# A change to a kernel

A Trainium2 kernel in raw Bass. Each change is traced through the code before it is run; then its result is given, and at the end why.

## The inputs

From the reference program:

~~~python
kernel_name = 'mk_cond_resid_d2_seqx_r8_bca9c8'
~~~

The reference program's inputs, by name, type and shape:

~~~text
x: float32 [64, 32, 512]
itok_B_6_15: int32 [64]
itok_B_0_23: int32 [64]
L0_cond_base_weight: float32 [512, 512]
L0_cond_base_bias: float32 [512]
L0_cond_lora_A_w: float32 [32, 16, 512]
L0_cond_lora_B_w: float32 [32, 512, 16]
L1_cond_W: float32 [512, 512]
L1_cond_b: float32 [512]
L1_cond_lora_As: float32 [32, 512, 16]
L1_cond_lora_Bs: float32 [32, 16, 512]
~~~

## The kernel

This version passes the check below.

~~~python
from contextlib import ExitStack
import concourse.bass as bass
from concourse import mybir
F32 = mybir.dt.float32
F32R = mybir.dt.float32r
I32 = mybir.dt.int32
U32 = mybir.dt.uint32
ALU = mybir.AluOpType
P = 128
BATCHES, SEQ, FEATURES = 64, 32, 512
ADAPTERS, RANK = 32, 16
TOKENS = BATCHES * SEQ
SLICES = FEATURES // P
CHUNK = 512
CHUNKS = TOKENS // CHUNK
GROUP_BATCHES = P // RANK
GROUP = GROUP_BATCHES * SEQ
GROUPS = CHUNK // GROUP
CHUNK_BATCHES = CHUNK // SEQ
LAYERS = 2
LORA_SCALE = (1.0, 2.0)
DMA = 16
HI, LO = 0, 1
PASSES = ((HI, HI), (HI, LO), (LO, HI))
def lora_layers_kernel(nc, xT, ids, ids_by_row, w, bias, lora_a, lora_b, outT):
    with ExitStack() as ctx:
        def sb(name, shape, dt=F32):
            return ctx.enter_context(nc.sbuf_tensor(name, shape, dt))
        def psum(name, shape):
            return ctx.enter_context(nc.psum_tensor(name, shape, F32))
        def sem(name):
            return ctx.enter_context(nc.semaphore(name))
        def pair(make, name, *args):
            return [make(f"{name}{n}", *args) for n in range(2)]
        def parts(name, shape):
            return [[sb(f"{name}{n}_{part}", shape, F32R) for part in ("hi", "lo")] for n in range(2)]
        x = sb("x_all", [P, SLICES, TOKENS])
        x_parts = parts("x", [P, SLICES, CHUNK])
        w_raw = pair(sb, "w_raw", [P, SLICES, FEATURES])
        w_parts = parts("w", [P, SLICES, SLICES, P])
        bias_sb = sb("bias_sb", [P, LAYERS * SLICES])
        a_raw = pair(sb, "a_raw", [P, CHUNK_BATCHES, SLICES, RANK])
        a_parts = parts("a", [P, SLICES, CHUNK_BATCHES, RANK])
        b_raw = pair(sb, "b_raw", [P, CHUNKS * GROUPS, FEATURES])
        b_parts = parts("b", [P, GROUPS, FEATURES])
        h_masked = sb("h_masked", [P, GROUPS, GROUP])
        h_parts = [sb(f"h_{part}", [P, GROUPS, GROUP], F32R) for part in ("hi", "lo")]
        own_batch = sb("own_batch", [P, GROUP_BATCHES, SEQ])
        ids_sb = sb("ids_sb", [1, LAYERS * BATCHES], I32)
        ids_row_sb = sb("ids_row_sb", [P, LAYERS * CHUNKS * GROUPS], I32)
        partition = sb("partition", [P, 1], I32)
        rank_row = sb("rank_row", [P, 1], I32)
        rank_row_f = sb("rank_row_f", [P, 1])
        b_index = sb("b_index", [P, LAYERS * CHUNKS * GROUPS], U32)
        out_bank = [psum(f"out_bank{m}", [P, CHUNK]) for m in range(SLICES)]
        h_bank = [psum(f"h_bank{g}", [P, GROUP]) for g in range(GROUPS)]
        ids_landed = sem("ids_landed")
        ids_row_landed = sem("ids_row_landed")
        bias_landed = sem("bias_landed")
        w0_landed = [sem(f"w0_landed{k}") for k in range(SLICES)]
        w1_landed = sem("w1_landed")
        x0_landed = [sem(f"x0_landed{k}") for k in range(SLICES)]
        x1_landed = sem("x_chunk1_landed")
        x_rest_landed = sem("x_rest_landed")
        a_landed = pair(sem, "a_landed")
        b_first_landed = pair(sem, "b_first_landed")
        b_rest_landed = pair(sem, "b_rest_landed")
        stored = sem("stored")
        index_steps = sem("index_steps")
        mask_steps = sem("mask_steps")
        w_hi = pair(sem, "w_hi")
        w_lo = pair(sem, "w_lo")
        x_hi = pair(sem, "x_hi")
        x_lo = pair(sem, "x_lo")
        a_hi = pair(sem, "a_hi")
        a_lo = pair(sem, "a_lo")
        b_hi = pair(sem, "b_hi")
        b_lo = pair(sem, "b_lo")
        h_mask_done = sem("h_mask_done")
        h_hi = sem("h_hi")
        h_lo = sem("h_lo")
        bank_evicted = sem("bank_evicted")
        h_ready = sem("h_ready")
        bank_ready = sem("bank_ready")
        xT_v = xT.rearrange("(p k) t -> p k t", k=SLICES)
        outT_v = outT.rearrange("(p k) t -> p k t", k=SLICES)
        w_v = [v.rearrange("(p k) m q -> p k (m q)", k=SLICES) for v in w]
        def chunk_of(c):
            return bass.ds(c * CHUNK, CHUNK)
        def f32(ap):
            return ap.bitcast(F32)
        block = ctx.enter_context(nc.Block())
        @block.sync
        def _(sp):
            for k in range(SLICES):
                sp.dma_start(w_raw[0][:, k, :], w_v[0][:, k, :]).then_inc(w0_landed[k], DMA)
                sp.dma_start(x[:, k, 0:CHUNK], xT_v[:, k, 0:CHUNK]).then_inc(x0_landed[k], DMA)
            sp.wait_ge(ids_landed, DMA)
            id_regs = [sp.alloc_register(f"adapter_id{b}") for b in range(CHUNK_BATCHES)]
            def gather_a(s, n, c):
                sp.load(id_regs, ids_sb[0:1, bass.ds(n * BATCHES + c * CHUNK_BATCHES, CHUNK_BATCHES)])
                for b in range(CHUNK_BATCHES):
                    adapter = sp.snap(id_regs[b], min_val=0, max_val=ADAPTERS - 1)
                    sp.dma_start(a_raw[s][:, b, :, :].rearrange("p k r -> p (k r)"),
                                 lora_a[n][bass.ds(adapter, 1)].rearrange("a p e -> (a p) e")
                                 ).then_inc(a_landed[s], DMA)
            gather_a(0, 0, 0)
            gather_a(1, 0, 1)
            with sp.Fori(0, CHUNKS - 2) as j:
                sp.wait_ge(a_lo[0], j + 1)
                gather_a(0, 1, j)
                sp.wait_ge(a_lo[1], j + 1)
                gather_a(1, 0, j + 2)
            sp.wait_ge(a_lo[0], CHUNKS - 1)
            gather_a(0, 1, CHUNKS - 2)
            sp.wait_ge(a_lo[1], CHUNKS - 1)
            gather_a(1, 1, CHUNKS - 1)
        @block.gpsimd
        def _(pool):
            pool.iota(partition[:], pattern=[[0, 1]], base=0, channel_multiplier=1).then_inc(index_steps, 1)
            pool.dma_start(ids_row_sb[:], ids_by_row).then_inc(ids_row_landed, DMA)
            pool.memset(own_batch[:], 1.0).then_inc(mask_steps, 1)
            pool.wait_ge(index_steps, 4)
            def gather_b(n, g, landed):
                col = n * CHUNKS * GROUPS + g
                pool.indirect_dma_start(
                    out=b_raw[n][:, g, :], out_offset=None, in_=lora_b[n],
                    in_offset=bass.IndirectOffsetOnAxis(ap=b_index[:, col:col + 1], axis=0),
                ).then_inc(landed, DMA)
            for g in range(GROUPS):
                gather_b(0, g, b_first_landed[0])
            pool.wait_ge(mask_steps, 1)
            pool.affine_select(out=own_batch[:], in_=own_batch[:], compare_op=ALU.is_ge, fill=0.0, base=0,
                               pattern=[[-RANK, GROUP_BATCHES], [0, SEQ]],
                               channel_multiplier=1).then_inc(mask_steps, 1)
            pool.wait_ge(mask_steps, 2)
            pool.affine_select(out=own_batch[:], in_=own_batch[:], compare_op=ALU.is_ge, fill=0.0,
                               base=RANK - 1, pattern=[[RANK, GROUP_BATCHES], [0, SEQ]],
                               channel_multiplier=-1).then_inc(mask_steps, 1)
            pool.wait_ge(x0_landed[SLICES - 1], DMA)
            pool.dma_start(x[:, :, CHUNK:2 * CHUNK], xT_v[:, :, CHUNK:2 * CHUNK]).then_inc(x1_landed, DMA)
            for g in range(GROUPS, CHUNKS * GROUPS):
                gather_b(0, g, b_rest_landed[0])
            pool.dma_start(w_raw[1][:], w_v[1]).then_inc(w1_landed, DMA)
            for g in range(GROUPS):
                gather_b(1, g, b_first_landed[1])
            for c in range(2, CHUNKS):
                pool.dma_start(x[:, :, c * CHUNK:(c + 1) * CHUNK],
                               xT_v[:, :, c * CHUNK:(c + 1) * CHUNK]).then_inc(x_rest_landed, DMA)
            for g in range(GROUPS, CHUNKS * GROUPS):
                gather_b(1, g, b_rest_landed[1])
            def low_parts(s, n, c, phases_of_set):
                pool.wait_ge(a_hi[s], phases_of_set + 1)
                pool.tensor_tensor(a_parts[s][LO][:], a_raw[s][:].rearrange("p b k r -> p k b r"),
                                   f32(a_parts[s][HI][:]), ALU.subtract).then_inc(a_lo[s], 1)
                pool.wait_ge(b_hi[s], phases_of_set + 1)
                pool.tensor_tensor(b_parts[s][LO][:], b_raw[n][:, bass.ds(c * GROUPS, GROUPS), :],
                                   f32(b_parts[s][HI][:]), ALU.subtract).then_inc(b_lo[s], 1)
            low_parts(1, 0, 1, 0)
            with pool.Fori(0, CHUNKS - 2) as j:
                low_parts(0, 1, j, j + 1)
                low_parts(1, 0, j + 2, j + 1)
            low_parts(0, 1, CHUNKS - 2, CHUNKS - 1)
            low_parts(1, 1, CHUNKS - 1, CHUNKS - 1)
        @block.scalar
        def _(act):
            act.dma_start(ids_sb[:], ids).then_inc(ids_landed, DMA)
            act.dma_start(bias_sb[:], bias).then_inc(bias_landed, DMA)
            act.wait_ge(index_steps, 2)
            nc.scalar.copy(rank_row_f[:], rank_row[:]).then_inc(index_steps, 1)
            def x_high(s, c, k):
                nc.scalar.copy(x_parts[s][HI][:, k, :], x[:, k, chunk_of(c)]).then_inc(x_hi[s], 1)
            def a_high(s):
                nc.scalar.copy(a_parts[s][HI][:], a_raw[s][:].rearrange("p b k r -> p k b r")
                               ).then_inc(a_hi[s], 1)
            def b_high(s, n, c):
                nc.scalar.copy(b_parts[s][HI][:], b_raw[n][:, bass.ds(c * GROUPS, GROUPS), :]
                               ).then_inc(b_hi[s], 1)
            def prepare(s, n, c, q, phases_of_set):
                act.wait_ge(bank_ready, SLICES * (q - 1))
                for k in range(SLICES):
                    x_high(s, c, k)
                act.wait_ge(a_landed[s], DMA * CHUNK_BATCHES * (phases_of_set + 1))
                a_high(s)
                b_high(s, n, c)
            def h_high(q):
                for g in range(GROUPS):
                    act.wait_ge(h_mask_done, GROUPS * q + g + 1)
                    nc.scalar.copy(h_parts[HI][:, g, :], h_masked[:, g, :]).then_inc(h_hi, 1)
            def store(c, q):
                for m in range(SLICES):
                    act.wait_ge(bank_evicted, SLICES * q + m + 1)
                    act.dma_start(outT_v[:, m, chunk_of(c)], x[:, m, chunk_of(c)]).then_inc(stored, DMA)
            for k in range(SLICES):
                act.wait_ge(w0_landed[k], DMA)
                nc.scalar.copy(w_parts[0][HI][:, k, :, :], w_raw[0][:, k, :]).then_inc(w_hi[0], 1)
                act.wait_ge(x0_landed[k], DMA)
                x_high(0, 0, k)
            act.wait_ge(b_first_landed[0], DMA * GROUPS)
            b_high(0, 0, 0)
            act.wait_ge(a_landed[0], DMA * CHUNK_BATCHES)
            a_high(0)
            act.wait_ge(x1_landed, DMA)
            for k in range(SLICES):
                x_high(1, 1, k)
            h_high(0)
            act.wait_ge(a_landed[1], DMA * CHUNK_BATCHES)
            a_high(1)
            act.wait_ge(b_rest_landed[0], DMA * GROUPS * (CHUNKS - 1))
            b_high(1, 0, 1)
            act.wait_ge(w1_landed, DMA)
            for k in range(SLICES):
                nc.scalar.copy(w_parts[1][HI][:, k, :, :], w_raw[1][:, k, :]).then_inc(w_hi[1], 1)
            act.wait_ge(b_first_landed[1], DMA * GROUPS)
            def prepare_l1(j):
                act.wait_ge(bank_evicted, SLICES * (2 * j + 1))
                prepare(0, 1, j, 2 * j + 2, j + 1)
            prepare_l1(0)
            h_high(1)
            act.wait_ge(x_rest_landed, DMA * (CHUNKS - 2))
            act.wait_ge(b_rest_landed[1], DMA * GROUPS * (CHUNKS - 1))
            with act.Fori(0, CHUNKS - 2) as j:
                prepare(1, 0, j + 2, 2 * j + 3, j + 1)
                h_high(2 * j + 2)
                store(j, 2 * j + 2)
                prepare_l1(j + 1)
                h_high(2 * j + 3)
            act.wait_ge(bank_evicted, SLICES * (2 * CHUNKS - 2))
            prepare(1, 1, CHUNKS - 1, 2 * CHUNKS - 1, CHUNKS - 1)
            h_high(2 * CHUNKS - 2)
            store(CHUNKS - 2, 2 * CHUNKS - 2)
            h_high(2 * CHUNKS - 1)
            store(CHUNKS - 1, 2 * CHUNKS - 1)
            act.wait_ge(stored, DMA * SLICES * CHUNKS)
        @block.vector
        def _(dve):
            dve.wait_ge(index_steps, 1)
            dve.tensor_scalar(rank_row[:], partition[:], RANK - 1, None, ALU.bitwise_and
                              ).then_inc(index_steps, 1)
            dve.wait_ge(index_steps, 3)
            dve.wait_ge(ids_row_landed, DMA)
            dve.tensor_scalar(b_index[:], ids_row_sb[:], float(RANK), rank_row_f[:, 0:1], ALU.mult, ALU.add
                              ).then_inc(index_steps, 1)
            def w_low(n, k):
                dve.wait_ge(w_hi[n], k + 1)
                dve.tensor_tensor(w_parts[n][LO][:, k, :, :].rearrange("p m q -> p (m q)"),
                                  w_raw[n][:, k, :],
                                  f32(w_parts[n][HI][:, k, :, :]).rearrange("p m q -> p (m q)"),
                                  ALU.subtract).then_inc(w_lo[n], 1)
            def x_low(s, c, phases_of_set):
                for k in range(SLICES):
                    dve.wait_ge(x_hi[s], SLICES * phases_of_set + k + 1)
                    dve.tensor_tensor(x_parts[s][LO][:, k, :], x[:, k, chunk_of(c)],
                                      f32(x_parts[s][HI][:, k, :]), ALU.subtract).then_inc(x_lo[s], 1)
            def mask_and_low(n, q):
                for g in range(GROUPS):
                    dve.wait_ge(h_ready, GROUPS * q + g + 1)
                    dve.scalar_tensor_tensor(
                        out=h_masked[:, g, :], in0=h_bank[g][:], scalar=LORA_SCALE[n],
                        in1=own_batch[:].rearrange("p b s -> p (b s)"), op0=ALU.mult, op1=ALU.mult,
                    ).then_inc(h_mask_done, 1)
                for g in range(GROUPS):
                    dve.wait_ge(h_hi, GROUPS * q + g + 1)
                    dve.tensor_tensor(h_parts[LO][:, g, :], h_masked[:, g, :],
                                      f32(h_parts[HI][:, g, :]), ALU.subtract).then_inc(h_lo, 1)
            def evict(n, c, q):
                for m in range(SLICES):
                    dve.wait_ge(bank_ready, SLICES * q + m + 1)
                    col = n * SLICES + m
                    dve.scalar_tensor_tensor(
                        out=x[:, m, chunk_of(c)], in0=out_bank[m][:], scalar=bias_sb[:, col:col + 1],
                        in1=x[:, m, chunk_of(c)], op0=ALU.add, op1=ALU.add).then_inc(bank_evicted, 1)
            for k in range(SLICES):
                w_low(0, k)
                dve.wait_ge(x_hi[0], k + 1)
                dve.tensor_tensor(x_parts[0][LO][:, k, :], x[:, k, 0:CHUNK],
                                  f32(x_parts[0][HI][:, k, :]), ALU.subtract).then_inc(x_lo[0], 1)
            dve.wait_ge(b_hi[0], 1)
            dve.tensor_tensor(b_parts[0][LO][:], b_raw[0][:, 0:GROUPS, :], f32(b_parts[0][HI][:]),
                              ALU.subtract).then_inc(b_lo[0], 1)
            dve.wait_ge(a_hi[0], 1)
            dve.tensor_tensor(a_parts[0][LO][:], a_raw[0][:].rearrange("p b k r -> p k b r"),
                              f32(a_parts[0][HI][:]), ALU.subtract).then_inc(a_lo[0], 1)
            dve.wait_ge(mask_steps, 3)
            dve.wait_ge(bias_landed, DMA)
            x_low(1, 1, 0)
            mask_and_low(0, 0)
            evict(0, 0, 0)
            for k in range(SLICES):
                w_low(1, k)
            x_low(0, 0, 1)
            mask_and_low(0, 1)
            evict(0, 1, 1)
            with dve.Fori(0, CHUNKS - 2) as j:
                x_low(1, j + 2, j + 1)
                mask_and_low(1, 2 * j + 2)
                evict(1, j, 2 * j + 2)
                x_low(0, j + 1, j + 2)
                mask_and_low(0, 2 * j + 3)
                evict(0, j + 2, 2 * j + 3)
            x_low(1, CHUNKS - 1, CHUNKS - 1)
            mask_and_low(1, 2 * CHUNKS - 2)
            evict(1, CHUNKS - 2, 2 * CHUNKS - 2)
            mask_and_low(1, 2 * CHUNKS - 1)
            evict(1, CHUNKS - 1, 2 * CHUNKS - 1)
        @block.tensor
        def _(pe):
            def base(s, n, m, k, part_of_w, part_of_x, first):
                return nc.tensor.matmul(out_bank[m][:], w_parts[n][part_of_w][:, k, m, :],
                                        x_parts[s][part_of_x][:, k, :], start=first, stop=False)
            def lora_down(s, g):
                b0 = g * GROUP_BATCHES
                for k in range(SLICES):
                    for i, (part_of_a, part_of_x) in enumerate(PASSES):
                        last = nc.tensor.matmul(
                            h_bank[g][:],
                            a_parts[s][part_of_a][:, k, b0:b0 + GROUP_BATCHES, :].rearrange("p b r -> p (b r)"),
                            x_parts[s][part_of_x][:, k, g * GROUP:(g + 1) * GROUP],
                            start=(k == 0 and i == 0), stop=(k == SLICES - 1 and i == len(PASSES) - 1))
                last.then_inc(h_ready, 1)
            def lora_up(s, m):
                for g in range(GROUPS):
                    for i, (part_of_b, part_of_h) in enumerate(PASSES):
                        last = nc.tensor.matmul(
                            out_bank[m][:, g * GROUP:(g + 1) * GROUP],
                            b_parts[s][part_of_b][:, g, m * P:(m + 1) * P], h_parts[part_of_h][:, g, :],
                            start=False, stop=(g == GROUPS - 1 and i == len(PASSES) - 1))
                last.then_inc(bank_ready, 1)
            def phase(s, n, q, phases_of_set):
                for m in range(SLICES):
                    pe.wait_ge(bank_evicted, SLICES * (q - 1) + m + 1)
                    for k in range(SLICES):
                        if m == 0:
                            pe.wait_ge(x_lo[s], SLICES * phases_of_set + k + 1)
                        for i, (part_of_w, part_of_x) in enumerate(PASSES):
                            base(s, n, m, k, part_of_w, part_of_x, k == 0 and i == 0)
                    if m == 0:
                        pe.wait_ge(a_lo[s], phases_of_set + 1)
                        for g in range(GROUPS):
                            pe.wait_ge(h_mask_done, GROUPS * (q - 1) + g + 1)
                            lora_down(s, g)
                    if m == 1:
                        pe.wait_ge(b_lo[s], phases_of_set + 1)
                        pe.wait_ge(h_lo, GROUPS * (q + 1))
                        lora_up(s, 0)
                    if m >= 1:
                        lora_up(s, m)
            for k in range(SLICES):
                pe.wait_ge(w_hi[0], k + 1)
                pe.wait_ge(x_hi[0], k + 1)
                for m in range(SLICES):
                    base(0, 0, m, k, HI, HI, k == 0)
                pe.wait_ge(w_lo[0], k + 1)
                for m in range(SLICES):
                    base(0, 0, m, k, LO, HI, False)
                pe.wait_ge(x_lo[0], k + 1)
                for m in range(SLICES):
                    base(0, 0, m, k, HI, LO, False)
            pe.wait_ge(a_lo[0], 1)
            for g in range(GROUPS):
                lora_down(0, g)
            pe.wait_ge(b_lo[0], 1)
            pe.wait_ge(h_lo, GROUPS)
            for m in range(SLICES):
                lora_up(0, m)
            with pe.Fori(0, CHUNKS - 1) as j:
                phase(1, 0, 2 * j + 1, j)
                pe.wait_ge(w_lo[1], SLICES)
                phase(0, 1, 2 * j + 2, j + 1)
            phase(1, 1, 2 * CHUNKS - 1, CHUNKS - 1)
def kernel(x, itok_B_6_15, itok_B_0_23, L0_cond_base_weight, L0_cond_base_bias, L0_cond_lora_A_w,
           L0_cond_lora_B_w, L1_cond_W, L1_cond_b, L1_cond_lora_As, L1_cond_lora_Bs):
    import numpy as np
    import concourse.bacc as bacc
    from concourse.bass_utils import run_bass_kernel_spmd
    def arr(a):
        return np.ascontiguousarray(np.asarray(a))
    def feature_slices(a):
        a = np.asarray(a)
        return arr(a.reshape(a.shape[:-1] + (P, SLICES)).swapaxes(-1, -2))
    ids = np.stack([np.asarray(itok_B_6_15), np.asarray(itok_B_0_23)])
    by_row = np.repeat(ids.reshape(LAYERS, CHUNKS * GROUPS, GROUP_BATCHES).transpose(2, 0, 1), RANK, axis=0)
    ins = {
        "in_xT": arr(np.asarray(x).reshape(TOKENS, FEATURES).T),
        "in_ids": arr(ids.reshape(1, LAYERS * BATCHES)),
        "in_ids_by_row": arr(by_row.reshape(P, LAYERS * CHUNKS * GROUPS)),
        "in_w0": feature_slices(np.asarray(L0_cond_base_weight).T),
        "in_w1": feature_slices(np.asarray(L1_cond_W).T),
        "in_bias": arr(np.concatenate([np.asarray(L0_cond_base_bias).reshape(P, SLICES),
                                       np.asarray(L1_cond_b).reshape(P, SLICES)], axis=1)),
        "in_a0": arr(np.asarray(L0_cond_lora_A_w).transpose(0, 2, 1)).reshape(ADAPTERS, P, SLICES * RANK),
        "in_a1": arr(L1_cond_lora_As).reshape(ADAPTERS, P, SLICES * RANK),
        "in_b0": feature_slices(np.asarray(L0_cond_lora_B_w).transpose(0, 2, 1)).reshape(
            ADAPTERS * RANK, FEATURES),
        "in_b1": feature_slices(L1_cond_lora_Bs).reshape(ADAPTERS * RANK, FEATURES),
    }
    nc = bacc.Bacc("TRN2", target_bir_lowering=False, num_devices=1)
    t = {name: nc.dram_tensor(name, a.shape, mybir.dt.from_np(a.dtype), kind="ExternalInput").ap()
         for name, a in ins.items()}
    out = nc.dram_tensor("out_yT", (FEATURES, TOKENS), F32, kind="ExternalOutput").ap()
    lora_layers_kernel(nc, t["in_xT"], t["in_ids"], t["in_ids_by_row"], (t["in_w0"], t["in_w1"]),
                       t["in_bias"], (t["in_a0"], t["in_a1"]), (t["in_b0"], t["in_b1"]), out)
    r = run_bass_kernel_spmd(nc, [ins], core_ids=[0])
    return arr(r.results[0]["out_yT"].T).reshape(BATCHES, SEQ, FEATURES)
~~~

## The check

Each version is built for the chip and then run in the instruction-level simulator with its race detector on. The run must end, and the outputs must be finite and agree with the reference within bounds. A version can fail by a data race, a semaphore race, a deadlock, NaN or inf, wrong values, a read of memory that it has not written, or a refusal by the build. The simulator fills memory that was never written with NaN and refuses most reads of bytes that still belong to an earlier tile. The race detector takes semaphore waits and drains, with what follows from them, as order. Queue order serves between TensorE's matmuls and transposes, except in the row-tile case below; on another engine it does not order a compute instruction's write after an earlier compute instruction's read, whatever the distance. It also counts as data races, when nothing orders them, two engines on one PSUM bank and 32-partition quadrant, reads included; two matmuls from different row tiles of one tiling mode into one bank and quadrant; and two Pool instructions in which different Q7 cores both read or both write the same 16 partitions, the cores being counted from each operand's start partition. A wait on an engine's compute instruction covers its earlier compute instructions. Most reads of SBUF or PSUM bytes last written under another tensor's name are refused, padding included.

## Change 1, to the kernel above

~~~diff
--- before.py
+++ after.py
@@ -17,8 +17,14 @@
 GROUP = GROUP_BATCHES * SEQ
 GROUPS = CHUNK // GROUP
 CHUNK_BATCHES = CHUNK // SEQ
+QUADS = 2
+QUAD_BATCHES = GROUP_BATCHES // QUADS
+QUAD_ROWS = QUAD_BATCHES * RANK
+QUAD = QUAD_BATCHES * SEQ
+CHUNK_QUADS = GROUPS * QUADS
 LAYERS = 2
 LORA_SCALE = (1.0, 2.0)
+H_STEPS = 4
 DMA = 16
 HI, LO = 0, 1
 PASSES = ((HI, HI), (HI, LO), (LO, HI))
@@ -35,17 +41,20 @@
         def parts(name, shape):
             return [[sb(f"{name}{n}_{part}", shape, F32R) for part in ("hi", "lo")] for n in range(2)]
         x = sb("x_all", [P, SLICES, TOKENS])
-        x_parts = parts("x", [P, SLICES, CHUNK])
+        x_parts = pair(sb, "x_parts", [P, 2, SLICES, CHUNK], F32R)
         w_raw = pair(sb, "w_raw", [P, SLICES, FEATURES])
         w_parts = parts("w", [P, SLICES, SLICES, P])
         bias_sb = sb("bias_sb", [P, LAYERS * SLICES])
-        a_raw = pair(sb, "a_raw", [P, CHUNK_BATCHES, SLICES, RANK])
-        a_parts = parts("a", [P, SLICES, CHUNK_BATCHES, RANK])
+        a_raw = pair(sb, "a_raw", [P, CHUNK_QUADS, QUAD_BATCHES, SLICES, RANK])
+        a_parts = pair(sb, "a_parts", [P, CHUNK_QUADS, 2, QUAD_BATCHES, SLICES, RANK], F32R)
         b_raw = pair(sb, "b_raw", [P, CHUNKS * GROUPS, FEATURES])
         b_parts = parts("b", [P, GROUPS, FEATURES])
-        h_masked = sb("h_masked", [P, GROUPS, GROUP])
+        h_other = sb("h_other", [P, GROUPS, 2, QUAD])
+        h_both = sb("h_both", [P, GROUPS, 2, QUAD])
+        h_sum = sb("h_sum", [P, GROUPS, QUAD])
+        h_masked = sb("h_masked", [P, GROUPS, QUAD])
         h_parts = [sb(f"h_{part}", [P, GROUPS, GROUP], F32R) for part in ("hi", "lo")]
-        own_batch = sb("own_batch", [P, GROUP_BATCHES, SEQ])
+        own_batch = sb("own_batch", [P, QUAD_BATCHES, SEQ])
         ids_sb = sb("ids_sb", [1, LAYERS * BATCHES], I32)
         ids_row_sb = sb("ids_row_sb", [P, LAYERS * CHUNKS * GROUPS], I32)
         partition = sb("partition", [P, 1], I32)
@@ -53,7 +62,7 @@
         rank_row_f = sb("rank_row_f", [P, 1])
         b_index = sb("b_index", [P, LAYERS * CHUNKS * GROUPS], U32)
         out_bank = [psum(f"out_bank{m}", [P, CHUNK]) for m in range(SLICES)]
-        h_bank = [psum(f"h_bank{g}", [P, GROUP]) for g in range(GROUPS)]
+        h_bank = [psum(f"h_bank{g}", [P, QUADS, 2, QUAD]) for g in range(GROUPS)]
         ids_landed = sem("ids_landed")
         ids_row_landed = sem("ids_row_landed")
         bias_landed = sem("bias_landed")
@@ -63,8 +72,8 @@
         x1_landed = sem("x_chunk1_landed")
         x_rest_landed = sem("x_rest_landed")
         a_landed = pair(sem, "a_landed")
-        b_first_landed = pair(sem, "b_first_landed")
-        b_rest_landed = pair(sem, "b_rest_landed")
+        b_landed = [sem(f"b_landed_phase{q}") for q in range(3)]
+        b_rest_landed = sem("b_rest_landed")
         stored = sem("stored")
         index_steps = sem("index_steps")
         mask_steps = sem("mask_steps")
@@ -76,9 +85,11 @@
         a_lo = pair(sem, "a_lo")
         b_hi = pair(sem, "b_hi")
         b_lo = pair(sem, "b_lo")
-        h_mask_done = sem("h_mask_done")
+        h_moved = sem("h_moved")
+        h_steps = sem("h_steps")
         h_hi = sem("h_hi")
         h_lo = sem("h_lo")
+        h_zero = sem("h_zero")
         bank_evicted = sem("bank_evicted")
         h_ready = sem("h_ready")
         bank_ready = sem("bank_ready")
@@ -89,6 +100,12 @@
             return bass.ds(c * CHUNK, CHUNK)
         def f32(ap):
             return ap.bitcast(F32)
+        def a_part(s, part):
+            return a_parts[s][:, :, part].rearrange("p u b k r -> p u (b k r)")
+        def a_quads(s):
+            return a_raw[s][:].rearrange("p u b k r -> p u (b k r)")
+        def quad_rows(u):
+            return slice(u * QUAD_ROWS, (u + 1) * QUAD_ROWS)
         block = ctx.enter_context(nc.Block())
         @block.sync
         def _(sp):
@@ -101,7 +118,7 @@
                 sp.load(id_regs, ids_sb[0:1, bass.ds(n * BATCHES + c * CHUNK_BATCHES, CHUNK_BATCHES)])
                 for b in range(CHUNK_BATCHES):
                     adapter = sp.snap(id_regs[b], min_val=0, max_val=ADAPTERS - 1)
-                    sp.dma_start(a_raw[s][:, b, :, :].rearrange("p k r -> p (k r)"),
+                    sp.dma_start(a_raw[s][:, b // QUAD_BATCHES, b % QUAD_BATCHES, :, :].rearrange("p k r -> p (k r)"),
                                  lora_a[n][bass.ds(adapter, 1)].rearrange("a p e -> (a p) e")
                                  ).then_inc(a_landed[s], DMA)
             gather_a(0, 0, 0)
@@ -127,36 +144,45 @@
                     out=b_raw[n][:, g, :], out_offset=None, in_=lora_b[n],
                     in_offset=bass.IndirectOffsetOnAxis(ap=b_index[:, col:col + 1], axis=0),
                 ).then_inc(landed, DMA)
+            def load_chunk(c, landed):
+                pool.dma_start(x[:, :, c * CHUNK:(c + 1) * CHUNK],
+                               xT_v[:, :, c * CHUNK:(c + 1) * CHUNK]).then_inc(landed, DMA)
             for g in range(GROUPS):
-                gather_b(0, g, b_first_landed[0])
+                gather_b(0, g, b_landed[0])
             pool.wait_ge(mask_steps, 1)
-            pool.affine_select(out=own_batch[:], in_=own_batch[:], compare_op=ALU.is_ge, fill=0.0, base=0,
-                               pattern=[[-RANK, GROUP_BATCHES], [0, SEQ]],
-                               channel_multiplier=1).then_inc(mask_steps, 1)
-            pool.wait_ge(mask_steps, 2)
-            pool.affine_select(out=own_batch[:], in_=own_batch[:], compare_op=ALU.is_ge, fill=0.0,
-                               base=RANK - 1, pattern=[[RANK, GROUP_BATCHES], [0, SEQ]],
-                               channel_multiplier=-1).then_inc(mask_steps, 1)
-            pool.wait_ge(x0_landed[SLICES - 1], DMA)
-            pool.dma_start(x[:, :, CHUNK:2 * CHUNK], xT_v[:, :, CHUNK:2 * CHUNK]).then_inc(x1_landed, DMA)
-            for g in range(GROUPS, CHUNKS * GROUPS):
-                gather_b(0, g, b_rest_landed[0])
+            for u in range(QUADS):
+                rows = own_batch[u * QUAD_ROWS:(u + 1) * QUAD_ROWS]
+                pool.affine_select(out=rows, in_=rows, compare_op=ALU.is_ge, fill=0.0, base=0,
+                                   pattern=[[-RANK, QUAD_BATCHES], [0, SEQ]],
+                                   channel_multiplier=1).then_inc(mask_steps, 1)
+            pool.wait_ge(mask_steps, 1 + QUADS)
+            for u in range(QUADS):
+                rows = own_batch[u * QUAD_ROWS:(u + 1) * QUAD_ROWS]
+                pool.affine_select(out=rows, in_=rows, compare_op=ALU.is_ge, fill=0.0, base=RANK - 1,
+                                   pattern=[[RANK, QUAD_BATCHES], [0, SEQ]],
+                                   channel_multiplier=-1).then_inc(mask_steps, 1)
+            pool.wait_ge(a_landed[0], DMA * CHUNK_BATCHES)
+            load_chunk(1, x1_landed)
+            for g in range(GROUPS, 2 * GROUPS):
+                gather_b(0, g, b_landed[1])
+            pool.wait_ge(a_landed[1], DMA * CHUNK_BATCHES)
             pool.dma_start(w_raw[1][:], w_v[1]).then_inc(w1_landed, DMA)
             for g in range(GROUPS):
-                gather_b(1, g, b_first_landed[1])
-            for c in range(2, CHUNKS):
-                pool.dma_start(x[:, :, c * CHUNK:(c + 1) * CHUNK],
-                               xT_v[:, :, c * CHUNK:(c + 1) * CHUNK]).then_inc(x_rest_landed, DMA)
-            for g in range(GROUPS, CHUNKS * GROUPS):
-                gather_b(1, g, b_rest_landed[1])
+                gather_b(1, g, b_landed[2])
             def low_parts(s, n, c, phases_of_set):
                 pool.wait_ge(a_hi[s], phases_of_set + 1)
-                pool.tensor_tensor(a_parts[s][LO][:], a_raw[s][:].rearrange("p b k r -> p k b r"),
-                                   f32(a_parts[s][HI][:]), ALU.subtract).then_inc(a_lo[s], 1)
+                pool.tensor_tensor(a_part(s, LO), a_quads(s), f32(a_part(s, HI)), ALU.subtract
+                                   ).then_inc(a_lo[s], 1)
                 pool.wait_ge(b_hi[s], phases_of_set + 1)
                 pool.tensor_tensor(b_parts[s][LO][:], b_raw[n][:, bass.ds(c * GROUPS, GROUPS), :],
                                    f32(b_parts[s][HI][:]), ALU.subtract).then_inc(b_lo[s], 1)
             low_parts(1, 0, 1, 0)
+            for c in range(2, CHUNKS):
+                load_chunk(c, x_rest_landed)
+                for g in range(c * GROUPS, (c + 1) * GROUPS):
+                    gather_b(0, g, b_rest_landed)
+            for g in range(GROUPS, CHUNKS * GROUPS):
+                gather_b(1, g, b_rest_landed)
             with pool.Fori(0, CHUNKS - 2) as j:
                 low_parts(0, 1, j, j + 1)
                 low_parts(1, 0, j + 2, j + 1)
@@ -169,10 +195,9 @@
             act.wait_ge(index_steps, 2)
             nc.scalar.copy(rank_row_f[:], rank_row[:]).then_inc(index_steps, 1)
             def x_high(s, c, k):
-                nc.scalar.copy(x_parts[s][HI][:, k, :], x[:, k, chunk_of(c)]).then_inc(x_hi[s], 1)
+                nc.scalar.copy(x_parts[s][:, HI, k, :], x[:, k, chunk_of(c)]).then_inc(x_hi[s], 1)
             def a_high(s):
-                nc.scalar.copy(a_parts[s][HI][:], a_raw[s][:].rearrange("p b k r -> p k b r")
-                               ).then_inc(a_hi[s], 1)
+                nc.scalar.copy(a_part(s, HI), a_quads(s)).then_inc(a_hi[s], 1)
             def b_high(s, n, c):
                 nc.scalar.copy(b_parts[s][HI][:], b_raw[n][:, bass.ds(c * GROUPS, GROUPS), :]
                                ).then_inc(b_hi[s], 1)
@@ -183,57 +208,71 @@
                 act.wait_ge(a_landed[s], DMA * CHUNK_BATCHES * (phases_of_set + 1))
                 a_high(s)
                 b_high(s, n, c)
+            def h_move(q):
+                for g in range(GROUPS):
+                    act.wait_ge(h_ready, GROUPS * q + g + 1)
+                    for u in range(QUADS):
+                        nc.scalar.copy(h_other[quad_rows(u), g, :, :],
+                                       h_bank[g][quad_rows(1 - u), u, :, :]).then_inc(h_moved, 1)
             def h_high(q):
                 for g in range(GROUPS):
-                    act.wait_ge(h_mask_done, GROUPS * q + g + 1)
-                    nc.scalar.copy(h_parts[HI][:, g, :], h_masked[:, g, :]).then_inc(h_hi, 1)
+                    act.wait_ge(h_steps, H_STEPS * (GROUPS * q + g + 1))
+                    for u in range(QUADS):
+                        nc.scalar.copy(h_parts[HI][quad_rows(u), g, u * QUAD:(u + 1) * QUAD],
+                                       h_masked[quad_rows(u), g, :]).then_inc(h_hi, 1)
             def store(c, q):
                 for m in range(SLICES):
                     act.wait_ge(bank_evicted, SLICES * q + m + 1)
                     act.dma_start(outT_v[:, m, chunk_of(c)], x[:, m, chunk_of(c)]).then_inc(stored, DMA)
             for k in range(SLICES):
-                act.wait_ge(w0_landed[k], DMA)
-                nc.scalar.copy(w_parts[0][HI][:, k, :, :], w_raw[0][:, k, :]).then_inc(w_hi[0], 1)
                 act.wait_ge(x0_landed[k], DMA)
                 x_high(0, 0, k)
-            act.wait_ge(b_first_landed[0], DMA * GROUPS)
+            act.wait_ge(b_landed[0], DMA * GROUPS)
             b_high(0, 0, 0)
             act.wait_ge(a_landed[0], DMA * CHUNK_BATCHES)
             a_high(0)
             act.wait_ge(x1_landed, DMA)
             for k in range(SLICES):
                 x_high(1, 1, k)
+            h_move(0)
             h_high(0)
             act.wait_ge(a_landed[1], DMA * CHUNK_BATCHES)
             a_high(1)
-            act.wait_ge(b_rest_landed[0], DMA * GROUPS * (CHUNKS - 1))
+            act.wait_ge(b_landed[1], DMA * GROUPS)
             b_high(1, 0, 1)
             act.wait_ge(w1_landed, DMA)
             for k in range(SLICES):
                 nc.scalar.copy(w_parts[1][HI][:, k, :, :], w_raw[1][:, k, :]).then_inc(w_hi[1], 1)
-            act.wait_ge(b_first_landed[1], DMA * GROUPS)
+            act.wait_ge(b_landed[2], DMA * GROUPS)
             def prepare_l1(j):
                 act.wait_ge(bank_evicted, SLICES * (2 * j + 1))
                 prepare(0, 1, j, 2 * j + 2, j + 1)
             prepare_l1(0)
+            h_move(1)
             h_high(1)
             act.wait_ge(x_rest_landed, DMA * (CHUNKS - 2))
-            act.wait_ge(b_rest_landed[1], DMA * GROUPS * (CHUNKS - 1))
+            act.wait_ge(b_rest_landed, DMA * GROUPS * (LAYERS * CHUNKS - 3))
             with act.Fori(0, CHUNKS - 2) as j:
                 prepare(1, 0, j + 2, 2 * j + 3, j + 1)
+                h_move(2 * j + 2)
                 h_high(2 * j + 2)
                 store(j, 2 * j + 2)
                 prepare_l1(j + 1)
+                h_move(2 * j + 3)
                 h_high(2 * j + 3)
             act.wait_ge(bank_evicted, SLICES * (2 * CHUNKS - 2))
             prepare(1, 1, CHUNKS - 1, 2 * CHUNKS - 1, CHUNKS - 1)
+            h_move(2 * CHUNKS - 2)
             h_high(2 * CHUNKS - 2)
             store(CHUNKS - 2, 2 * CHUNKS - 2)
+            h_move(2 * CHUNKS - 1)
             h_high(2 * CHUNKS - 1)
             store(CHUNKS - 1, 2 * CHUNKS - 1)
             act.wait_ge(stored, DMA * SLICES * CHUNKS)
         @block.vector
         def _(dve):
+            for part in (HI, LO):
+                dve.memset(f32(h_parts[part][:]), 0.0).then_inc(h_zero, 1)
             dve.wait_ge(index_steps, 1)
             dve.tensor_scalar(rank_row[:], partition[:], RANK - 1, None, ALU.bitwise_and
                               ).then_inc(index_steps, 1)
@@ -250,19 +289,29 @@
             def x_low(s, c, phases_of_set):
                 for k in range(SLICES):
                     dve.wait_ge(x_hi[s], SLICES * phases_of_set + k + 1)
-                    dve.tensor_tensor(x_parts[s][LO][:, k, :], x[:, k, chunk_of(c)],
-                                      f32(x_parts[s][HI][:, k, :]), ALU.subtract).then_inc(x_lo[s], 1)
+                    dve.tensor_tensor(x_parts[s][:, LO, k, :], x[:, k, chunk_of(c)],
+                                      f32(x_parts[s][:, HI, k, :]), ALU.subtract).then_inc(x_lo[s], 1)
             def mask_and_low(n, q):
                 for g in range(GROUPS):
-                    dve.wait_ge(h_ready, GROUPS * q + g + 1)
+                    before = H_STEPS * (GROUPS * q + g)
+                    for u in range(QUADS):
+                        dve.wait_ge(h_moved, QUADS * (GROUPS * q + g) + u + 1)
+                        dve.tensor_tensor(h_both[quad_rows(u), g, :, :], h_bank[g][quad_rows(u), u, :, :],
+                                          h_other[quad_rows(u), g, :, :], ALU.add).then_inc(h_steps, 1)
+                    dve.wait_ge(h_steps, before + 2)
+                    dve.tensor_tensor(h_sum[:, g, :], h_both[:, g, HI, :], h_both[:, g, LO, :], ALU.add
+                                      ).then_inc(h_steps, 1)
+                    dve.wait_ge(h_steps, before + 3)
                     dve.scalar_tensor_tensor(
-                        out=h_masked[:, g, :], in0=h_bank[g][:], scalar=LORA_SCALE[n],
+                        out=h_masked[:, g, :], in0=h_sum[:, g, :], scalar=LORA_SCALE[n],
                         in1=own_batch[:].rearrange("p b s -> p (b s)"), op0=ALU.mult, op1=ALU.mult,
-                    ).then_inc(h_mask_done, 1)
-                for g in range(GROUPS):
-                    dve.wait_ge(h_hi, GROUPS * q + g + 1)
-                    dve.tensor_tensor(h_parts[LO][:, g, :], h_masked[:, g, :],
-                                      f32(h_parts[HI][:, g, :]), ALU.subtract).then_inc(h_lo, 1)
+                    ).then_inc(h_steps, 1)
+                for g in range(GROUPS):
+                    for u in range(QUADS):
+                        dve.wait_ge(h_hi, QUADS * (GROUPS * q + g) + u + 1)
+                        block_of = (quad_rows(u), g, slice(u * QUAD, (u + 1) * QUAD))
+                        dve.tensor_tensor(h_parts[LO][block_of], h_masked[quad_rows(u), g, :],
+                                          f32(h_parts[HI][block_of]), ALU.subtract).then_inc(h_lo, 1)
             def evict(n, c, q):
                 for m in range(SLICES):
                     dve.wait_ge(bank_ready, SLICES * q + m + 1)
@@ -271,17 +320,20 @@
                         out=x[:, m, chunk_of(c)], in0=out_bank[m][:], scalar=bias_sb[:, col:col + 1],
                         in1=x[:, m, chunk_of(c)], op0=ALU.add, op1=ALU.add).then_inc(bank_evicted, 1)
             for k in range(SLICES):
+                dve.wait_ge(w0_landed[k], DMA)
+                dve.tensor_copy(w_parts[0][HI][:, k, :, :].rearrange("p m q -> p (m q)"), w_raw[0][:, k, :]
+                                ).then_inc(w_hi[0], 1)
                 w_low(0, k)
                 dve.wait_ge(x_hi[0], k + 1)
-                dve.tensor_tensor(x_parts[0][LO][:, k, :], x[:, k, 0:CHUNK],
-                                  f32(x_parts[0][HI][:, k, :]), ALU.subtract).then_inc(x_lo[0], 1)
+                dve.tensor_tensor(x_parts[0][:, LO, k, :], x[:, k, 0:CHUNK],
+                                  f32(x_parts[0][:, HI, k, :]), ALU.subtract).then_inc(x_lo[0], 1)
             dve.wait_ge(b_hi[0], 1)
             dve.tensor_tensor(b_parts[0][LO][:], b_raw[0][:, 0:GROUPS, :], f32(b_parts[0][HI][:]),
                               ALU.subtract).then_inc(b_lo[0], 1)
             dve.wait_ge(a_hi[0], 1)
-            dve.tensor_tensor(a_parts[0][LO][:], a_raw[0][:].rearrange("p b k r -> p k b r"),
-                              f32(a_parts[0][HI][:]), ALU.subtract).then_inc(a_lo[0], 1)
-            dve.wait_ge(mask_steps, 3)
+            dve.tensor_tensor(a_part(0, LO), a_quads(0), f32(a_part(0, HI)), ALU.subtract
+                              ).then_inc(a_lo[0], 1)
+            dve.wait_ge(mask_steps, 1 + 2 * QUADS)
             dve.wait_ge(bias_landed, DMA)
             x_low(1, 1, 0)
             mask_and_low(0, 0)
@@ -307,62 +359,68 @@
         def _(pe):
             def base(s, n, m, k, part_of_w, part_of_x, first):
                 return nc.tensor.matmul(out_bank[m][:], w_parts[n][part_of_w][:, k, m, :],
-                                        x_parts[s][part_of_x][:, k, :], start=first, stop=False)
+                                        x_parts[s][:, part_of_x, k, :], start=first, stop=False)
             def lora_down(s, g):
-                b0 = g * GROUP_BATCHES
-                for k in range(SLICES):
-                    for i, (part_of_a, part_of_x) in enumerate(PASSES):
+                for u in range(QUADS):
+                    quad = g * QUADS + u
+                    for k in range(SLICES):
                         last = nc.tensor.matmul(
-                            h_bank[g][:],
-                            a_parts[s][part_of_a][:, k, b0:b0 + GROUP_BATCHES, :].rearrange("p b r -> p (b r)"),
-                            x_parts[s][part_of_x][:, k, g * GROUP:(g + 1) * GROUP],
-                            start=(k == 0 and i == 0), stop=(k == SLICES - 1 and i == len(PASSES) - 1))
+                            h_bank[g][:, u, :, :], a_parts[s][:, quad, :, :, k, :],
+                            x_parts[s][:, :, k, quad * QUAD:(quad + 1) * QUAD],
+                            start=(k == 0), stop=(k == SLICES - 1))
                 last.then_inc(h_ready, 1)
-            def lora_up(s, m):
-                for g in range(GROUPS):
-                    for i, (part_of_b, part_of_h) in enumerate(PASSES):
-                        last = nc.tensor.matmul(
-                            out_bank[m][:, g * GROUP:(g + 1) * GROUP],
-                            b_parts[s][part_of_b][:, g, m * P:(m + 1) * P], h_parts[part_of_h][:, g, :],
-                            start=False, stop=(g == GROUPS - 1 and i == len(PASSES) - 1))
+            def lora_up(s, m, g):
+                for i, (part_of_b, part_of_h) in enumerate(PASSES):
+                    last = nc.tensor.matmul(
+                        out_bank[m][:, g * GROUP:(g + 1) * GROUP],
+                        b_parts[s][part_of_b][:, g, m * P:(m + 1) * P], h_parts[part_of_h][:, g, :],
+                        start=False, stop=(g == GROUPS - 1 and i == len(PASSES) - 1))
+                return last
+            def finish_bank(s, m):
+                for g in range(GROUPS):
+                    last = lora_up(s, m, g)
                 last.then_inc(bank_ready, 1)
             def phase(s, n, q, phases_of_set):
+                pe.wait_ge(x_lo[s], SLICES * (phases_of_set + 1))
+                pe.wait_ge(a_lo[s], phases_of_set + 1)
+                pe.wait_ge(h_steps, H_STEPS * GROUPS * q)
+                for g in range(GROUPS):
+                    lora_down(s, g)
                 for m in range(SLICES):
                     pe.wait_ge(bank_evicted, SLICES * (q - 1) + m + 1)
                     for k in range(SLICES):
-                        if m == 0:
-                            pe.wait_ge(x_lo[s], SLICES * phases_of_set + k + 1)
                         for i, (part_of_w, part_of_x) in enumerate(PASSES):
                             base(s, n, m, k, part_of_w, part_of_x, k == 0 and i == 0)
-                    if m == 0:
-                        pe.wait_ge(a_lo[s], phases_of_set + 1)
-                        for g in range(GROUPS):
-                            pe.wait_ge(h_mask_done, GROUPS * (q - 1) + g + 1)
-                            lora_down(s, g)
                     if m == 1:
                         pe.wait_ge(b_lo[s], phases_of_set + 1)
-                        pe.wait_ge(h_lo, GROUPS * (q + 1))
-                        lora_up(s, 0)
+                        pe.wait_ge(h_lo, QUADS * GROUPS * (q + 1))
+                        finish_bank(s, 0)
                     if m >= 1:
-                        lora_up(s, m)
+                        finish_bank(s, m)
             for k in range(SLICES):
                 pe.wait_ge(w_hi[0], k + 1)
                 pe.wait_ge(x_hi[0], k + 1)
                 for m in range(SLICES):
                     base(0, 0, m, k, HI, HI, k == 0)
                 pe.wait_ge(w_lo[0], k + 1)
-                for m in range(SLICES):
-                    base(0, 0, m, k, LO, HI, False)
+                if k < SLICES - 1:
+                    for m in range(SLICES):
+                        base(0, 0, m, k, LO, HI, False)
                 pe.wait_ge(x_lo[0], k + 1)
                 for m in range(SLICES):
                     base(0, 0, m, k, HI, LO, False)
             pe.wait_ge(a_lo[0], 1)
             for g in range(GROUPS):
                 lora_down(0, g)
+            for m in range(SLICES):
+                base(0, 0, m, SLICES - 1, LO, HI, False)
             pe.wait_ge(b_lo[0], 1)
-            pe.wait_ge(h_lo, GROUPS)
-            for m in range(SLICES):
-                lora_up(0, m)
+            for g in range(GROUPS):
+                pe.wait_ge(h_lo, QUADS * (g + 1))
+                for m in range(SLICES):
+                    last = lora_up(0, m, g)
+                    if g == GROUPS - 1:
+                        last.then_inc(bank_ready, 1)
             with pe.Fori(0, CHUNKS - 1) as j:
                 phase(1, 0, 2 * j + 1, j)
                 pe.wait_ge(w_lo[1], SLICES)
~~~

### Trace

**Step 1. Hunks in order.**
- Constants: GROUP = 256, GROUPS = 2, CHUNK_BATCHES = 16, CHUNKS = 4. New: QUADS = 2, QUAD_BATCHES = 4, QUAD_ROWS = 64, QUAD = 128, CHUNK_QUADS = 4, H_STEPS = 4.
- SBUF: `x_parts` and `a_parts` are packed hi/lo; `h_other`, `h_both`, `h_sum` are new; `h_masked` and `own_batch` are halved.
- PSUM: `h_bank` becomes [128, 2, 2, 128].
- Semaphores: `b_landed[0..2]`, one `b_rest_landed`, `h_moved`, `h_steps`, `h_zero`; `h_mask_done` goes.
- Helpers `a_part`, `a_quads`, `quad_rows`; `gather_a` has a new destination index.
- Pool: the mask is built in row halves, and loads are reordered behind `a_landed` waits.
- ACT: layouts, `h_move`, block-wise `h_high`; the w0 high copy leaves.
- DVE: memsets of `h_parts`, w0 high copy, a four-step combination per group.
- PE: `lora_down` packs hi/lo, `lora_up` takes g, `phase` runs `lora_down` first.

**Step 2. Space and bank shape.** One `h_bank` is 2·2·128·4 = 2048 bytes, one bank; two of them plus four `out_bank` make six. SBUF in KiB: x 32, x_parts 32, w_raw 16, w_parts 32, a_raw 8, a_parts 16, b_raw 32, b_parts 16, h_other and h_both 4, h_sum and h_masked 2, h_parts 4, mask 0.5. That is about 194.5, well below 208.

**Step 3. Is the packed product right?** The stationary operand `a_parts[s][:, quad, :, :, k, :]` is [128, 2, 4, 16], 128 columns: output rows 0-63 come from A hi, 64-127 from A lo. The moving operand is [128, 2, 128], 256 columns: x hi, then x lo. The output `h_bank[g][:, u, :, :]` has 256 columns. Adding the two row halves and the two column halves gives all four products, with lo·lo extra and tiny. Quad u is placed at rows 64u onward, row 64u + 16b + r, which matches the `b_raw` row (4u+b)·16+r. The values are sound. Quad u = 1 begins with `start=(k == 0)` and clears the bank's bits, but group u = 0 is finished by then, and its data stay.

**Step 4. Mask.** On each 64-row slice the selects keep 0 ≤ p−16b ≤ 15, with p counted from the slice's start. Rows 64-127 are served by cores counted from 64, unlike the memset. Does anything order them? `pool.wait_ge(mask_steps, 1)` comes after the memset, and `1 + QUADS` = 3 separates the rounds; slices in one round are disjoint. DVE waits for 5, which equals 1+2+2. Ordered.

**Step 5. Load counts.** `b_rest_landed` receives 2·2 gathers for layer 0 and 6 for layer 1, ten in all; the wait is 2·(8−3) = 10. `x_rest_landed` receives 2 = CHUNKS−2. `b_landed[0..2]` receive 2 each. Pool's waits on `a_landed[0]` and `[1]` at 256 need only the SP gathers issued before any `a_lo` wait, so they end. Pool issues the w1 load and `b_landed[2]` gathers before `low_parts(1, 0, 1, 0)`, so ACT's waits for them do not depend on that call. No cycle appears.

**Step 6. Zeros in `h_parts`.** The off-diagonal blocks come from DVE's memsets at the head of its queue. PE waits for `h_lo`, a later DVE increment, so the zeros are covered. ACT writes HI blocks after `h_steps` ≥ 4, which also follows the memsets. The memset passes through an F32 view of an F32R tensor; whether a builder check objects is not visible in the lines, and zero is exact in either format.

**Step 7. ACT and DVE on `h_bank`, phase 0, g = 0.** PE's `last.then_inc(h_ready, 1)` makes it 1. ACT passes `act.wait_ge(h_ready, GROUPS * q + g + 1)` and issues, with no wait between them:
- u = 0: reads `h_bank[0][64:128, 0]`, then h_moved = 1;
- u = 1: reads `h_bank[0][0:64, 1]`, then h_moved = 2.

DVE for u = 0 has `dve.wait_ge(h_moved, QUADS * (GROUPS * q + g) + u + 1)`, threshold 1, then reads `h_bank[g][quad_rows(0), 0, :, :]`, partitions 0-63 of the same bank. Does anything hold ACT's u = 1 copy away from this read? ACT needs nothing from DVE before it, and DVE requires only the first copy. The columns differ (256-511 against 0-255), but the PSUM page of the Trainium skill says a collision goes by bank and 32-partition quadrant, reads against reads included. Both reads touch quadrants 0 and 1 of one bank, with no wait either way. This is the suspicion that does not close.

DVE's u = 1 add waits for h_moved = 2, after both copies of the group, so it is safe.

**Step 8. Other trips.** In phase 3, g = 1, the add for u = 0 waits for 2·(2·3+1)+1 = 15, while the copy for u = 1 brings 16. The overlap is the same. The last phase, q = 7, g = 1, waits for 31 of 32. Every group in every phase has the unordered pair.

**Step 9. Reuse across phases.** PE enters phase q after `pe.wait_ge(h_steps, H_STEPS * GROUPS * q)`: q = 1 needs 8, after all of phase 0's DVE reads, of which each group's u = 1 read follows both ACT copies. So PE's overwrite of `h_bank` and ACT's overwrite of `h_other` are ordered. PE writing `h_bank[1]` while ACT reads `h_bank[0]` is on another bank. ACT's overwrite of `h_parts` in phase q follows `h_ready` of phase q, behind `lora_up` of q−1 in PE's program order.

**Step 10. New operands.** The adds read one PSUM and one SBUF tensor with equal start partitions. The ACT copies shift 64 partitions between 0 and 64. The DVE chain waits for `before + 2` and `before + 3`, and the mask's result reaches ACT at 4. Those close on their waits.

**Step 11. Weighing.** Arithmetic, counts and reuse hold. The first expected fault is the pair from step 7: ACT's second copy and DVE's first add in one PSUM bank and quadrants 0 and 1, with nothing ordering them on any schedule. A build objection to the F32 memset view is only a lesser possibility. The forecast is a data race through a PSUM bank conflict.

Verdict before the run: it fails with a data race (chance of passing: 4 in 100).

### Result

The version was refused by the build.

~~~text
AssertionError: matmul: the stationary operand (lhsT) lowers to [[2048, 128], [64, 8], [1, 16]], which must be a [K, M] pattern with exactly one free dimension (got 3 dims including the partition dim); slice or rearrange lhsT so its free dims merge (the compiler back end: "RHS AP can only have one free dimension")
  line 459, in kernel: lora_layers_kernel(nc, t["in_xT"], t["in_ids"], t["in_ids_by_row"], (t["in_w0"], t["in_w1"]),
  line 358, in lora_layers_kernel: @block.tensor
  line 414, in _: lora_down(0, g)
  line 367, in lora_down: last = nc.tensor.matmul(
~~~

## Trying a fix

The message gives the lowered `lhsT`: 128 partitions, then [64, 8] and [1, 16]. The change slices `a_parts[s][:, quad, :, :, k, :]` from a layout ending `QUAD_BATCHES, SLICES, RANK`. One batch spans 4·16 = 64 elements, so each 16-element rank run is followed by a gap; part and batch merge into 8, rank cannot. A repair needs `SLICES` outside part, batch and rank, giving 128 contiguous columns. The k/b reorder then belongs in the copies and subtracts, taken per quad so each view keeps three free dimensions and the adapter DMAs stay whole. Step 7 names a separate fault that this refusal hid: threshold 1 admits DVE's u = 0 read beside ACT's second copy in one bank. That wait must count both copies.

~~~diff
--- before.py
+++ after.py
@@ -47,5 +47,5 @@
         bias_sb = sb("bias_sb", [P, LAYERS * SLICES])
         a_raw = pair(sb, "a_raw", [P, CHUNK_QUADS, QUAD_BATCHES, SLICES, RANK])
-        a_parts = pair(sb, "a_parts", [P, CHUNK_QUADS, 2, QUAD_BATCHES, SLICES, RANK], F32R)
+        a_parts = pair(sb, "a_parts", [P, CHUNK_QUADS, SLICES, 2, QUAD_BATCHES, RANK], F32R)
         b_raw = pair(sb, "b_raw", [P, CHUNKS * GROUPS, FEATURES])
         b_parts = parts("b", [P, GROUPS, FEATURES])
@@ -101,8 +101,8 @@
         def f32(ap):
             return ap.bitcast(F32)
-        def a_part(s, part):
-            return a_parts[s][:, :, part].rearrange("p u b k r -> p u (b k r)")
-        def a_quads(s):
-            return a_raw[s][:].rearrange("p u b k r -> p u (b k r)")
+        def a_part(s, u, part):
+            return a_parts[s][:, u, :, part, :, :]
+        def a_quad(s, u):
+            return a_raw[s][:, u, :, :, :].rearrange("p b k r -> p k b r")
         def quad_rows(u):
             return slice(u * QUAD_ROWS, (u + 1) * QUAD_ROWS)
@@ -172,6 +172,8 @@
             def low_parts(s, n, c, phases_of_set):
                 pool.wait_ge(a_hi[s], phases_of_set + 1)
-                pool.tensor_tensor(a_part(s, LO), a_quads(s), f32(a_part(s, HI)), ALU.subtract
-                                   ).then_inc(a_lo[s], 1)
+                for u in range(CHUNK_QUADS):
+                    last = pool.tensor_tensor(a_part(s, u, LO), a_quad(s, u), f32(a_part(s, u, HI)),
+                                              ALU.subtract)
+                last.then_inc(a_lo[s], 1)
                 pool.wait_ge(b_hi[s], phases_of_set + 1)
                 pool.tensor_tensor(b_parts[s][LO][:], b_raw[n][:, bass.ds(c * GROUPS, GROUPS), :],
@@ -198,5 +200,7 @@
                 nc.scalar.copy(x_parts[s][:, HI, k, :], x[:, k, chunk_of(c)]).then_inc(x_hi[s], 1)
             def a_high(s):
-                nc.scalar.copy(a_part(s, HI), a_quads(s)).then_inc(a_hi[s], 1)
+                for u in range(CHUNK_QUADS):
+                    last = nc.scalar.copy(a_part(s, u, HI), a_quad(s, u))
+                last.then_inc(a_hi[s], 1)
             def b_high(s, n, c):
                 nc.scalar.copy(b_parts[s][HI][:], b_raw[n][:, bass.ds(c * GROUPS, GROUPS), :]
@@ -296,5 +300,5 @@
                     before = H_STEPS * (GROUPS * q + g)
                     for u in range(QUADS):
-                        dve.wait_ge(h_moved, QUADS * (GROUPS * q + g) + u + 1)
+                        dve.wait_ge(h_moved, QUADS * (GROUPS * q + g + 1))
                         dve.tensor_tensor(h_both[quad_rows(u), g, :, :], h_bank[g][quad_rows(u), u, :, :],
                                           h_other[quad_rows(u), g, :, :], ALU.add).then_inc(h_steps, 1)
@@ -332,6 +336,7 @@
                               ALU.subtract).then_inc(b_lo[0], 1)
             dve.wait_ge(a_hi[0], 1)
-            dve.tensor_tensor(a_part(0, LO), a_quads(0), f32(a_part(0, HI)), ALU.subtract
-                              ).then_inc(a_lo[0], 1)
+            for u in range(CHUNK_QUADS):
+                last = dve.tensor_tensor(a_part(0, u, LO), a_quad(0, u), f32(a_part(0, u, HI)), ALU.subtract)
+            last.then_inc(a_lo[0], 1)
             dve.wait_ge(mask_steps, 1 + 2 * QUADS)
             dve.wait_ge(bias_landed, DMA)
@@ -366,5 +371,6 @@
                     for k in range(SLICES):
                         last = nc.tensor.matmul(
-                            h_bank[g][:, u, :, :], a_parts[s][:, quad, :, :, k, :],
+                            h_bank[g][:, u, :, :],
+                            a_parts[s][:, quad, k, :, :, :].rearrange("p t b r -> p (t b r)"),
                             x_parts[s][:, :, k, quad * QUAD:(quad + 1) * QUAD],
                             start=(k == 0), stop=(k == SLICES - 1))
~~~

The stationary operand becomes one run of 128, with the same column order and the same 16 KiB for both sets. Only the last of four quad instructions increments `a_hi` or `a_lo`, so every count stays, and a wait on it covers the earlier ones. Both copies of a group now finish before DVE reads its bank; ACT needs nothing from DVE there, so no cycle forms. The main remaining risk is a refusal of the F32 memset feeding F32R operands, which the first refusal may have hidden. Chance of passing: 77 in 100.

The patched version failed with a data race.

~~~text
RaceCondition: Serialization hazard (Pool instruction with Q7 core 4 reading SBUF partitions 64-79 then Pool instruction with Q7 core 0 reading SBUF partitions 64-79): the earlier instruction completes at semaphore $116 >= 32 and engine Pool has only waited for $116 >= 0 when the current instruction issues; two Q7 cores both reading, or both writing, the same 16 SBUF partitions at the same time can corrupt data and hang the Pool engine (seen on trn2 hardware). Make the Pool engine wait for the earlier instruction's completion before it issues the current one.
Earlier instruction:
[cut]
~~~

### A second try, on top of the first

The build now passes, so the layout fault is gone; the run stops at a different fault that the refusal hid. The earlier instruction uses Q7 core 4 on partitions 64-79, so it starts at partition 0; its end at 32 fits the second `gather_b(0, g, b_landed[0])`, likely its read of `b_index`. The later one, core 0 on 64-79, starts at partition 64: the new `affine_select` on `own_batch` rows 64-127. `mask_steps` at 1 covers only the memset. Step 4 compared the selects with that memset alone. The selects need `b_landed[0]` at 16·2 = 32 first. The mirror slip follows: `gather_b(0, 2, b_landed[1])` reads all rows without a wait for the last selects, so it needs `mask_steps` at 5.

~~~diff
--- before.py
+++ after.py
@@ -151,4 +151,5 @@
                 gather_b(0, g, b_landed[0])
             pool.wait_ge(mask_steps, 1)
+            pool.wait_ge(b_landed[0], DMA * GROUPS)
             for u in range(QUADS):
                 rows = own_batch[u * QUAD_ROWS:(u + 1) * QUAD_ROWS]
@@ -163,4 +164,5 @@
                                    channel_multiplier=-1).then_inc(mask_steps, 1)
             pool.wait_ge(a_landed[0], DMA * CHUNK_BATCHES)
+            pool.wait_ge(mask_steps, 1 + 2 * QUADS)
             load_chunk(1, x1_landed)
             for g in range(GROUPS, 2 * GROUPS):
~~~

The first wait drains both gathers before any instruction starts at partition 64; the second drains all four selects before instructions starting at partition 0 resume. The counts are exact: 32 from two gathers, 5 from one memset and four selects. Neither depends on later Pool work, so no cycle forms. Every other Pool instruction starts at partition 0. A further race elsewhere, hidden because the run stopped early, is the remaining risk. Chance of passing: 85 in 100.

The patched version passed the check.

The run confirms that the patched version builds and passes; it was not run on a chip. Both faults are cured. The pack becomes four instructions, and DVE's first add no longer overlaps ACT's second copy. The gathers now end before any select, though only those on rows 64-127 need it. No run tested the `h_moved` or `mask_steps` wait alone. "with that memset alone" is false: step 4 compared rounds too. "A repair needs `SLICES` outside part, batch and rank" is too strong: with `SLICES` innermost the three would also merge, into 128 columns with a step of 4 elements.

## Why change 1 failed

The stationary operand may have one free dimension; this rule comes from the build's message. The starting kernel was protected by `[P, SLICES, CHUNK_BATCHES, RANK]`, where batch and rank adjoin and `"p b r -> p (b r)"` merges to 128 contiguous elements.

The race's rule comes from the check: Q7 cores are counted from each operand's start partition, and two of them may not both read, or both write, the same 16 partitions unordered. Before the change the gathers and both selects started at partition 0, so each core kept its own rows.

On a chip. The build refuses this version, so no program exists and nothing reaches a chip.

The trace in hindsight. Step 3 went wrong. It read the stationary operand as "[128, 2, 4, 16], 128 columns" and checked the count and the arithmetic, not the steps between its elements. Step 10 listed new operands but left out this matmul.

Step 4 asked the right question of the cores, but compared the selects with the memset and with each other. It left out the gathers on either side of them, and its "Ordered." is false.

Step 7's pair was never reported by a run: the build stopped first, and the first try already held the stricter wait. By the printed waits and the PSUM page it stands in the failing version. Step 11 ranked it first, although a refusal by the build comes before any race, and gave the build only a lesser objection, to the memset's F32 view; the patched version keeps that view and passes.

To carry over. When a change re-lays a matmul's stationary operand, write out the step and count of each free dimension after slicing and confirm that they merge into one, before examining any ordering. When it moves a Pool operand's start partition, compare it with every Pool instruction before and after it, gathers included.
